# A change to a kernel

A Trainium2 kernel in Tile for eight cores. Each change is traced through the code before it is run; then its result is given, and at the end why.

## The inputs

From the reference program:

~~~python
kernel_name = 'mk_seq_postln_d2_jaxref_r8_8f603c'
~~~

The reference program's inputs, by name, type and shape, before any split over the cores:

~~~text
L0_attn_hidden_states: bfloat16 [16, 256, 128]
L0_attn_q_a: bfloat16 [16, 128, 64]
L0_attn_q_b: bfloat16 [16, 64, 8]
L0_attn_k_a: bfloat16 [16, 128, 64]
L0_attn_k_b: bfloat16 [16, 64, 8]
L0_attn_v_w: bfloat16 [128, 128]
L0_attn_v_b: bfloat16 [128]
L0_attn_o_w: bfloat16 [128, 128]
L0_attn_o_b: bfloat16 [128]
L0_ffn_w1_w: bfloat16 [512, 128]
L0_ffn_w1_s: bfloat16 [512]
L0_ffn_w2_w: bfloat16 [512, 128]
L0_ffn_w2_s: bfloat16 [512]
L0_ffn_h1_w: bfloat16 [512, 512]
L0_ffn_h1_s: bfloat16 [512]
L0_ffn_h2_w: bfloat16 [512, 512]
L0_ffn_h2_s: bfloat16 [512]
L0_ffn_w3_w: bfloat16 [128, 512]
L0_ffn_w3_s: bfloat16 [128]
L1_attn_W_qkv: bfloat16 [128, 384]
L1_attn_b_qkv: bfloat16 [384]
L1_attn_W_out: bfloat16 [128, 128]
L1_attn_b_out: bfloat16 [128]
L1_ffn_gate_W: bfloat16 [8, 128]
L1_ffn_gate_b: bfloat16 [8]
L1_ffn_wi_W: bfloat16 [512, 128]
L1_ffn_wi_b: bfloat16 [512]
L1_ffn_wo_W: bfloat16 [128, 512]
L1_ffn_wo_b: bfloat16 [128]
L1_ffn_lora_A: bfloat16 [8, 4, 128]
L1_ffn_lora_B: bfloat16 [8, 512, 4]
~~~

## The kernel

This version passes the check below.

~~~python
from contextlib import ExitStack
from concourse import bass, mybir
from concourse.masks import make_identity
F32 = mybir.dt.float32
BF = mybir.dt.bfloat16
I32 = mybir.dt.int32
ACT = mybir.ActivationFunctionType
ALU = mybir.AluOpType
AX = mybir.AxisListType
H = 16
P = 128
def input_shard_spec():
    return {"L0_attn_hidden_states": (("core_a", "core_b", "hbm"), None, None)}
def kernel(tc, ins, outs):
    nc = tc.nc
    out = outs[0]
    g = {k: v for k, v in ins.items()}
    nosync = mybir.DependencyInfo(mybir.DependencyClass.NoSync, mybir.DependencyReason.DATA)
    def after(a, b):
        if b is None:
            return
        tc.add_manual_dep(a.ins, b.ins.name, nosync, reason="issue order")
    with ExitStack() as es:
        const = es.enter_context(tc.sbuf_pool(name="const", bufs=1))
        ps = es.enter_context(tc.psum_pool(name="ps", bufs=3))
        wk = es.enter_context(tc.sbuf_pool(name="wk", bufs=2))
        mode = {"safe": False}
        def ms_tile(shape, dt, name):
            if mode["safe"]:
                return ps.tile(shape, dt, name=name, tag="sc", bufs=2)
            return ps.tile(shape, dt, name=name, tag="ms")
        def po_tile():
            if mode["safe"]:
                return ps.tile([P, 2, H, 9], F32, name="po", tag="sc", bufs=2)
            return ps.tile([P, 2, H, 9], F32, name="po", tag="po", bufs=1)
        def wt(shape, dt, name, tag=None, bufs=2):
            tag = tag or name
            if mode["safe"]:
                return wk.tile(shape, dt, name=name, tag="f_" + tag.replace("km1", "km0"), bufs=1)
            return wk.tile(shape, dt, name=name, tag=tag, bufs=bufs)
        def sc_tile(shape, dt, name):
            return ps.tile(shape, dt, name=name, tag="sc", bufs=2)
        x = g["L0_attn_hidden_states"]
        xf = x[:, :, :].rearrange("s t d -> (s t) d")
        xt = const.tile([P, 4, P], BF, name="xtok")
        nc.scalar.dma_start(out=xt[:], in_=xf.rearrange("(i p) d -> p i d", p=P))
        def a_load(nm):
            t = const.tile([P, 1, 1024], BF, name=nm + "aT")
            v = g[f"L0_attn_{nm}_a"][:, :, :].rearrange("h (c par) r -> (h c) (par r)", par=2)
            nc.sync.dma_start_transpose(out=t[:], in_=v)
            return t
        aT = {"k": a_load("k"), "q": a_load("q")}
        bn = const.tile([32, 512], BF, name="bn")
        nc.gpsimd.dma_start(out=bn[16:32, :], in_=g["L0_attn_k_b"][:, :, :].rearrange("h r e -> h (r e)"))
        nc.gpsimd.dma_start(out=bn[0:16, :], in_=g["L0_attn_q_b"][:, :, :].rearrange("h r e -> h (r e)"))
        vwn = const.tile([P, P], BF, name="vwn")
        nc.scalar.dma_start(out=vwn[:], in_=g["L0_attn_v_w"][:, :])
        def load_T(name, rows, cols):
            nb = cols // 128
            t = const.tile([P, nb, rows], BF, name=name + "_T")
            nc.sync.dma_start_transpose(out=t[:], in_=g[name][:, :])
            return t
        def bload(name, n):
            t = const.tile([P, n], BF, name=name + "_b")
            nc.gpsimd.dma_start(out=t[:], in_=g[name][:].partition_broadcast(P))
            return t
        def sload(shape, src, name):
            t = const.tile(shape, BF, name=name)
            nc.sync.dma_start(out=t[:], in_=src)
            return t
        w1T = load_T("L0_ffn_w1_w", 512, 128)
        w2T = load_T("L0_ffn_w2_w", 512, 128)
        h1T = load_T("L0_ffn_h1_w", 512, 512)
        owT = load_T("L0_attn_o_w", 128, 128)
        h2T = load_T("L0_ffn_h2_w", 512, 512)
        w3T = load_T("L0_ffn_w3_w", 128, 512)
        vb0 = sload([P, 1], g["L0_attn_v_b"][:].rearrange("(p o) -> p o", o=1), "vb0")
        ob0 = sload([1, P], g["L0_attn_o_b"][:].rearrange("(o n) -> o n", o=1), "ob0")
        wqkv = sload([P, 384], g["L1_attn_W_qkv"][:, :], "wqkv")
        bq1 = sload([P, 3], g["L1_attn_b_qkv"][:].rearrange("(c p) -> p c", p=P), "bq1")
        wout = sload([P, P], g["L1_attn_W_out"][:, :], "wout")
        bo1 = sload([1, P], g["L1_attn_b_out"][:].rearrange("(o n) -> o n", o=1), "bo1")
        bwo = sload([1, P], g["L1_ffn_wo_b"][:].rearrange("(o n) -> o n", o=1), "bwo")
        wiT = load_T("L1_ffn_wi_W", 512, 128)
        woT = load_T("L1_ffn_wo_W", 128, 512)
        gw = sload([8, P], g["L1_ffn_gate_W"][:, :], "gw")
        la = sload([32, P], g["L1_ffn_lora_A"][:, :, :].rearrange("e r d -> (e r) d"), "la")
        lbn = sload([8, 512, 4], g["L1_ffn_lora_B"][:, :, :], "lbn")
        wib = sload([8, 512], g["L1_ffn_wi_b"][:].partition_broadcast(8), "wib")
        ident = const.tile([P, P], BF, name="ident")
        make_identity(nc, ident[:])
        warm = const.tile([P, 1], F32, name="warm")
        nc.vector.memset(warm[:], 0.0)
        nc.scalar.activation(out=warm[:], in_=warm[:], func=ACT.Exp)
        w1s = bload("L0_ffn_w1_s", 512)
        w2s = bload("L0_ffn_w2_s", 512)
        h1s = bload("L0_ffn_h1_s", 512)
        h2s = bload("L0_ffn_h2_s", 512)
        w3s = bload("L0_ffn_w3_s", 128)
        gbias = bload("L1_ffn_gate_b", 8)
        mask = const.tile([P, H], F32, name="mask")
        nc.vector.tensor_reduce(out=mask[:], in_=ident[:].rearrange("p (h e) -> p h e", h=H), axis=AX.X, op=ALU.add)
        mhalf = const.tile([P, 2], F32, name="mhalf")
        nc.vector.memset(mhalf[:], -0.5)
        ones = const.tile([P, P], BF, name="ones")
        nc.vector.memset(ones[:], 1.0)
        vaug = {}
        for l in range(2):
            for s in range(2):
                t = const.tile([P, 2, H, 9], BF, name=f"vaug{l}{s}")
                nc.gpsimd.memset(t[:], 1.0)
                vaug[l, s] = t
        def dtransp(o, i):
            v = i.rearrange("p (c par) -> p par c", par=2)
            for par in range(2):
                nc.tensor.transpose(out=o[64 * par:64 * par + 64, :], in_=v[:, par, :], identity=ident[:])
        b2 = const.tile([P, 32, 2, 8], BF, name="b2")
        nc.vector.memset(b2[:], 0.0)
        pb = ms_tile([P, 8, 32], BF, "pb")
        for e in range(8):
            src = bn[:].rearrange("h (r e) -> h e r", e=8)[:, e, :]
            for par in range(2):
                nc.tensor.transpose(out=pb[64 * par:64 * par + 64, e, :], in_=src, identity=ident[0:32, 0:32])
        for par in range(2):
            r = slice(64 * par, 64 * par + 64)
            nc.vector.tensor_copy(out=b2[r, :, par, :], in_=pb[r].rearrange("r e c -> r c e"))
        wfold = {nm: const.tile([P, P], BF, name=nm + "fold") for nm in "kq"}
        def fold(nm, eng):
            pw = sc_tile([64, H, 2, 8], F32, "pw")
            off = 16 if nm == "k" else 0
            for h in range(H):
                nc.tensor.matmul(out=pw[:, h], lhsT=aT[nm][:, 0, h * 64:h * 64 + 64], rhs=b2[:, off + h],
                                 start=True, stop=True)
            for par in range(2):
                eng(out=wfold[nm][64 * par:64 * par + 64, :].rearrange("c (h e) -> c h e", h=H), in_=pw[:, :, par, :])
        fold("k", nc.vector.tensor_copy)
        xT = const.tile([P, 512], BF, name="xT0")
        for s in range(2):
            px = ms_tile([P, 2, P], BF, "px")
            for i in range(2):
                dtransp(px[:, i, :], xt[:, 2 * s + i, :])
            (nc.vector.tensor_copy if s == 0 else nc.scalar.copy)(
                out=xT[:, 256 * s:256 * s + 256], in_=px[:].rearrange("p i t -> p (i t)"))
            if s == 0:
                fold("q", nc.scalar.copy)
        vwT = const.tile([P, P], BF, name="vwT")
        def prep_v():
            pvw = ms_tile([P, P], BF, "pvw")
            dtransp(pvw[:], vwn[:])
            nc.scalar.copy(out=vwT[:], in_=pvw[:])
        bq1f = const.tile([P, 3], F32, name="bq1f")
        isE = float(1.0 / (128.0 ** 0.5))
        am = {}
        for s in range(2):
            am[s] = const.tile([P, 2, P], BF, name=f"am{s}")
        LB = const.tile([P, 512], BF, name="LB")
        GA = const.tile([P, 40], BF, name="GA")
        ewt = const.tile([P, 8], F32, name="ewt")
        crow = {}
        fin = {s: const.tile([P, 2, P], BF, name=f"fin{s}") for s in range(2)}
        every = {s: const.tile([P, 8, 2 * P], BF, name=f"every{s}") for s in range(2)}
        pin = {}
        def const_row(name, b, vcol=None, w=None, vscale=1.0, pe=None, dve=None):
            t = const.tile([P, P], BF, name=name)
            nc.gpsimd.memset(t[:], 0.0)
            if vcol is None:
                after(nc.vector.tensor_copy(out=t[0:1, :], in_=b[:]), dve)
            else:
                pr = ms_tile([1, P], F32, "pr")
                after(nc.tensor.matmul(out=pr[:], lhsT=vcol, rhs=w, start=True, stop=True), pe)
                after(nc.vector.scalar_tensor_tensor(out=t[0:1, :], in0=pr[:], scalar=vscale, in1=b[:],
                                                     op0=ALU.mult, op1=ALU.add), dve)
            crow[name] = t
        def scale_w(wT, nb, n, sc_, behind):
            i = nc.vector.tensor_tensor(out=wT[:], in0=wT[:], in1=sc_[:].unsqueeze(1).to_broadcast([P, nb, n]),
                                        op=ALU.mult)
            after(i, behind)
            return i
        def prep_l0():
            i = scale_w(w1T, 1, 512, w1s, pin["qkv01"])
            i = scale_w(w2T, 1, 512, w2s, i)
            scale_w(h1T, 4, 512, h1s, i)
        def prep_l0b():
            const_row("c0", ob0, vb0[:], owT[:, 0, :], pe=pin["pv"], dve=pin["y00"])
            i = scale_w(h2T, 4, 512, h2s, pin["y00"])
            scale_w(w3T, 4, 128, w3s, i)
        def prep_l1():
            pe, dve = pin["pe"], pin["dve"]
            after(nc.vector.tensor_copy(out=bq1f[:], in_=bq1[:]), dve)
            const_row("c1", bo1, bq1[:, 2:3], wout[:], isE, pe=pe, dve=dve)
            const_row("cwo", bwo, dve=dve)
            pg = ms_tile([P, 40], BF, "pg")
            after(nc.tensor.transpose(out=pg[:, 0:8], in_=gw[:], identity=ident[0:8, 0:8]), pe)
            after(nc.tensor.transpose(out=pg[:, 8:40], in_=la[:], identity=ident[0:32, 0:32]), pe)
            nc.vector.tensor_copy(out=GA[:, 0:8], in_=pg[:, 0:8])
            nc.vector.tensor_copy(out=GA[:, 8:40].rearrange("p (r e) -> p r e", r=4),
                                  in_=pg[:, 8:40].rearrange("p (e r) -> p r e", r=4))
            nc.gpsimd.memset(LB[:], 0.0)
            after(nc.gpsimd.tensor_copy(out=LB[32:40, :], in_=wib[:]), pin["pool"])
            pl = ms_tile([32, 512], F32, "plb")
            for r in range(4):
                sel = const.tile([8, 32], BF, name=f"sel{r}")
                nc.gpsimd.memset(sel[:], 0.0)
                nc.gpsimd.tensor_copy(out=sel[:, r * 8:(r + 1) * 8], in_=ident[0:8, 0:8])
                after(nc.tensor.matmul(out=pl[:], lhsT=sel[:], rhs=lbn[:, :, r], start=(r == 0), stop=(r == 3)), pe)
            nc.vector.tensor_copy(out=LB[0:32, :], in_=pl[:])
            for e in range(8):
                nc.gpsimd.memset(ewt[:, e:e + 1], float(8 - e))
            for s in range(2):
                nc.gpsimd.memset(am[s][:], 0.0)
        def even_odd(xTs):
            return xTs.rearrange("d (p b) -> d b p", b=2)
        def qkv(l, s, xTs, fast=False):
            q = wt([P, 256], BF, "qT", tag=f"qT{s}")
            km = wt([P, H, 256], BF, "km", tag=f"km{s}", bufs=1)
            wq = wfold["q"][:] if l == 0 else wqkv[:, 0:128]
            wkk = wfold["k"][:] if l == 0 else wqkv[:, 128:256]
            wv = vwT[:] if l == 0 else wqkv[:, 256:384]
            xq = xTs if l == 0 else even_odd(xTs)
            pk = ms_tile([P, 256], F32, "pk")
            pq = ms_tile([P, 256], F32, "pq")
            nc.tensor.matmul(out=pk[:], lhsT=wkk, rhs=xTs, start=True, stop=True)
            nc.tensor.matmul(out=pq[:] if l == 0 else pq[:].rearrange("p (b t) -> p b t", b=2), lhsT=wq, rhs=xq,
                             start=True, stop=True)
            k = wt([P, 256], BF, "kT", tag=f"kT{s}")
            if l == 0:
                nc.vector.tensor_copy(out=k[:], in_=pk[:])
                (nc.scalar.copy if fast else nc.vector.tensor_copy)(out=q[:], in_=pq[:])
            else:
                nc.vector.tensor_scalar_add(k[:], pk[:], bq1f[:, 1:2])
                nc.vector.tensor_scalar_add(q[:], pq[:], bq1f[:, 0:1])
            for h in range(H):
                nc.vector.tensor_scalar_mul(km[:, h, :], k[:], mask[:, h:h + 1])
                if fast and h == 3:
                    prep_v()
            pv = ms_tile([P, 2, P], F32, "pvv")
            for b in range(2):
                nc.tensor.matmul(out=pv[:, b, :], lhsT=xTs[:, b * P:(b + 1) * P], rhs=wv, start=True, stop=True)
            va = vaug[l, s]
            vo = va[:, :, :, 0:8]
            vi = pv[:].rearrange("p b (h e) -> p b h e", h=H)
            for b in range(2):
                if l == 0:
                    pin["qkv01"] = nc.vector.tensor_copy(out=vo[:, b], in_=vi[:, b])
                else:
                    nc.vector.tensor_scalar_mul(vo[:, b], vi[:, b], isE)
            return q, km, va
        SC = {0: float(1.0 / (8.0 ** 0.5)), 1: 1.0}
        def attn(l, s, qkm, res):
            q, km, va = qkm
            po = po_tile()
            w = 384 if l == 0 else 512
            for c in range(8):
                sc = sc_tile([P, 2, 512], F32, "sc")
                pr = wt([P, 2, 512], BF, "pr", tag="prob", bufs=6)
                for b in range(2):
                    h = 2 * c + b
                    nc.tensor.matmul(out=sc[:, b, 0:256], lhsT=km[:, h, 0:128], rhs=q[:], start=True, stop=True)
                    if l == 0:
                        nc.tensor.matmul(out=sc[:, b, 256:384], lhsT=km[:, h, 128:256], rhs=q[:, 128:256],
                                         start=True, stop=True)
                    else:
                        nc.tensor.matmul(out=sc[:, b, 256:512], lhsT=km[:, h, 128:256], rhs=q[:],
                                         start=True, stop=True)
                ex = nc.scalar.activation(out=pr[:, :, 0:w], in_=sc[:, :, 0:w], func=ACT.Exp, scale=SC[l])
                if "exp_after" in pin:
                    after(ex, pin.pop("exp_after"))
                pin["last_exp"] = ex
                if l == 0:
                    dg = pr[:].rearrange("p b (u t) -> p b u t", u=4)[:, :, 0:3:2, :]
                    nc.gpsimd.affine_select(out=dg, in_=dg, pattern=[[0, 2], [0, 2], [1, 128]],
                                            compare_op=ALU.is_ge, fill=0.0, base=0, channel_multiplier=-1)
                for b in range(2):
                    h = 2 * c + b
                    if l == 0:
                        nc.tensor.matmul(out=po[:, 0, h, :], lhsT=pr[:, b, 0:128], rhs=va[:, 0, h, :],
                                         start=True, stop=True)
                        nc.tensor.matmul(out=po[:, 1, h, :], lhsT=pr[:, b, 128:256], rhs=va[:, 0, h, :],
                                         start=True, stop=False)
                        pin["pv"] = nc.tensor.matmul(out=po[:, 1, h, :], lhsT=pr[:, b, 256:384], rhs=va[:, 1, h, :],
                                                     start=False, stop=True)
                    else:
                        for qb in range(2):
                            for kb in range(2):
                                o = kb * 256 + qb * 128
                                nc.tensor.matmul(out=po[:, qb, h, :], lhsT=pr[:, b, o:o + 128], rhs=va[:, kb, h, :],
                                                 start=(kb == 0), stop=(kb == 1))
                yield
            res.append(normalize(l, s, po, True))
        def normalize(l, s, po, checked):
            rec = wt([P, 2, H], F32, "rec", tag="rec")
            nc.vector.reciprocal(out=rec[:], in_=po[:, :, :, 8])
            y = wt([P, 2, P], BF, "y", tag="y")
            for qb in range(2):
                pin[f"y{l}{s}"] = nc.vector.tensor_tensor(
                    out=y[:, qb, :].rearrange("p (h e) -> p h e", h=H), in0=po[:, qb, :, 0:8],
                                        in1=rec[:, qb, :].unsqueeze(2).to_broadcast([P, H, 8]), op=ALU.mult)
            if checked:
                ok = okt[s]
                lo = wt([P, 2 * H], F32, "lo", tag="lo")
                r = rec[:].rearrange("p b h -> p (b h)")
                nc.vector.tensor_scalar(out=lo[:], in0=r, scalar1=1e25, scalar2=None, op0=ALU.is_le)
                nc.vector.scalar_tensor_tensor(out=ok[:, l, :], in0=r, scalar=1e-27, in1=lo[:],
                                               op0=ALU.is_ge, op1=ALU.mult)
            return y
        okt = {s: const.tile([P, 2, 2 * H], BF, name=f"okt{s}") for s in range(2)}
        def attn_safe(l, s, qkm):
            q, km, va = qkm
            po = po_tile()
            for h in range(H):
                for qb in range(2):
                    pss = ms_tile([P, 256], F32, "pss")
                    nc.tensor.matmul(out=pss[:], lhsT=q[:, qb * P:(qb + 1) * P], rhs=km[:, h, :],
                                     start=True, stop=True)
                    sb = wt([P, 256], F32, "sb", tag="sb")
                    nc.vector.tensor_copy(out=sb[:], in_=pss[:])
                    if l == 0:
                        nc.gpsimd.affine_select(out=sb[:], in_=sb[:], pattern=[[-1, 256]], compare_op=ALU.is_ge,
                                                fill=-3.0e38, base=qb * P, channel_multiplier=1)
                    mx = wt([P, 1], F32, "smx", tag="smx")
                    nc.vector.tensor_reduce(out=mx[:], in_=sb[:], axis=AX.X, op=ALU.max)
                    nc.vector.tensor_scalar_mul(mx[:], mx[:], -SC[l])
                    pr = wt([P, 256], BF, "spr", tag="spr")
                    nc.scalar.activation(out=pr[:], in_=sb[:], func=ACT.Exp, scale=SC[l], bias=mx[:])
                    pt = ms_tile([P, 2, P], BF, "spt")
                    for kb in range(2):
                        nc.tensor.transpose(out=pt[:, kb, :], in_=pr[:, kb * P:(kb + 1) * P], identity=ident[:])
                    pT = wt([P, 2, P], BF, "spT", tag="spT")
                    nc.vector.tensor_copy(out=pT[:], in_=pt[:])
                    for kb in range(2):
                        nc.tensor.matmul(out=po[:, qb, h, :], lhsT=pT[:, kb, :], rhs=va[:, kb, h, :],
                                         start=(kb == 0), stop=(kb == 1))
            return normalize(l, s, po, False)
        def transp(y, tag):
            pt = ms_tile([P, 2, P], BF, "ptr")
            for b in range(2):
                nc.tensor.transpose(out=pt[:, b, :], in_=y[:, b, :], identity=ident[:])
            o = wt([P, 256], BF, "oT", tag=tag)
            nc.vector.tensor_copy(out=o[:], in_=pt[:].rearrange("p b t -> p (b t)"))
            return o
        def resid(pp, res_tok=None, res_T=None, cr=None):
            if res_tok is not None:
                nc.tensor.matmul(out=pp[:], lhsT=ident[:], rhs=res_tok, start=True, stop=False)
            else:
                for b in range(2):
                    nc.tensor.matmul(out=pp[:, b, :], lhsT=res_T[:, b, :], rhs=ident[:], start=(b == 0), stop=False)
            if cr is not None:
                nc.tensor.matmul(out=pp[:], lhsT=ones[:], rhs=cr[:].unsqueeze(1).to_broadcast([P, 2, P]),
                                 start=False, stop=False)
        def ln(pp, xn):
            st = wt([P, 2, 6], F32, "st", tag="st")
            mv = wt([P, 2, 2], F32, "mv", tag="mv")
            for b in range(2):
                nc.vector.bn_stats(out=st[:, b, :], in_=pp[:, b, :])
                nc.vector.bn_aggr(out=mv[:, b, :], in_=st[:, b, :])
            ve = wt([P, 2], F32, "ve", tag="ve")
            nc.vector.tensor_scalar_add(ve[:], mv[:, :, 1], 1e-5)
            rs = wt([P, 2], F32, "rs", tag="rs")
            i = nc.gpsimd.tensor_tensor(out=rs[:], in0=ve[:], in1=mhalf[:], op=ALU.pow)
            pin["pool"] = i
            for b in range(2):
                pin["dve"] = nc.vector.tensor_scalar(out=xn[:, b, :], in0=pp[:, b, :], scalar1=mv[:, b, 0:1],
                                                     scalar2=rs[:, b:b + 1], op0=ALU.subtract, op1=ALU.mult)
            return i
        def proj_ln(y, w, cr, xn, res_tok=None, res_T=None):
            pp = ms_tile([P, 2, P], F32, "pp")
            resid(pp, res_tok, res_T, cr)
            yT = transp(y, "yT")
            for b in range(2):
                pin["pe"] = nc.tensor.matmul(out=pp[:, b, :], lhsT=yT[:, b * P:(b + 1) * P], rhs=w,
                                             start=False, stop=(b == 1))
            return ln(pp, xn)
        def ffn0(xTs, res, xn, s, fast):
            h = wt([P, 4, 256], BF, "h0", tag="h0")
            for hf in range(2):
                u1 = ms_tile([P, 2, 256], F32, "u1")
                u2 = ms_tile([P, 2, 256], F32, "u2")
                for m in range(2):
                    mt = hf * 2 + m
                    nc.tensor.matmul(out=u1[:, m, :], lhsT=w1T[:, 0, mt * P:(mt + 1) * P], rhs=xTs, start=True, stop=True)
                for m in range(2):
                    mt = hf * 2 + m
                    nc.tensor.matmul(out=u2[:, m, :], lhsT=w2T[:, 0, mt * P:(mt + 1) * P], rhs=xTs, start=True, stop=True)
                th = wt([P, 2, 256], F32, "th", tag="th")
                t = nc.scalar.activation(out=th[:], in_=u1[:], func=ACT.Tanh, scale=0.5)
                if fast and s == 0 and hf == 0:
                    pin["tanh0"] = t
                v = wt([P, 2, 256], F32, "v", tag="v")
                nc.vector.scalar_tensor_tensor(out=v[:], in0=th[:], scalar=1.0, in1=u2[:], op0=ALU.add, op1=ALU.mult)
                nc.vector.scalar_tensor_tensor(out=h[:, 2 * hf:2 * hf + 2, :], in0=v[:], scalar=0.5, in1=u1[:],
                                               op0=ALU.mult, op1=ALU.mult)
            for wT, tg in ((h1T, "h1"), (h2T, "h2")):
                hn = wt([P, 4, 256], BF, name=tg, tag=tg)
                for hf in range(2):
                    u = ms_tile([P, 2, 256], F32, "u")
                    for m in range(2):
                        mt = hf * 2 + m
                        for kt in range(4):
                            nc.tensor.matmul(out=u[:, m, :], lhsT=wT[:, kt, mt * P:(mt + 1) * P], rhs=h[:, kt, :],
                                             start=(kt == 0), stop=(kt == 3))
                    ge = nc.scalar.activation(out=hn[:, 2 * hf:2 * hf + 2, :], in_=u[:], func=ACT.Gelu)
                    if fast:
                        if "gelu_after" in pin:
                            after(ge, pin.pop("gelu_after"))
                        pin["last_gelu"] = ge
                h = hn
            pp = ms_tile([P, 2, P], F32, "pp")
            resid(pp, res)
            for b in range(2):
                for kt in range(4):
                    nc.tensor.matmul(out=pp[:, b, :], lhsT=h[:, kt, b * P:(b + 1) * P], rhs=w3T[:, kt, :],
                                     start=False, stop=(b == 1 and kt == 3))
            return ln(pp, xn)
        def ffn1(s, xTs, res, xn):
            pl = ms_tile([P, 2, 40], F32, "plg")
            for b in range(2):
                nc.tensor.matmul(out=pl[:, b, :], lhsT=xTs[:, b * P:(b + 1) * P], rhs=GA[:], start=True, stop=True)
            lg = wt([P, 2, 8], F32, "lg", tag="lg")
            nc.vector.tensor_tensor(out=lg[:], in0=pl[:, :, 0:8], in1=gbias[:].unsqueeze(1).to_broadcast([P, 2, 8]), op=ALU.add)
            mx = wt([P, 2], F32, "mx", tag="mx")
            nc.vector.tensor_reduce(out=mx[:], in_=lg[:], axis=AX.X, op=ALU.max)
            eq = wt([P, 2, 8], F32, "eq", tag="eq")
            nc.vector.tensor_tensor(out=eq[:], in0=lg[:], in1=mx[:].unsqueeze(2).to_broadcast([P, 2, 8]), op=ALU.is_ge)
            nc.vector.tensor_tensor(out=eq[:], in0=eq[:], in1=ewt[:].unsqueeze(1).to_broadcast([P, 2, 8]), op=ALU.mult)
            m2 = wt([P, 2], F32, "m2", tag="m2")
            nc.vector.tensor_reduce(out=m2[:], in_=eq[:], axis=AX.X, op=ALU.max)
            a = am[s]
            nc.vector.tensor_tensor(out=a[:, :, 32:40], in0=eq[:], in1=m2[:].unsqueeze(2).to_broadcast([P, 2, 8]), op=ALU.is_equal)
            for b in range(2):
                nc.vector.tensor_tensor(out=a[:, b, 0:32].rearrange("p (r e) -> p r e", r=4),
                                        in0=pl[:, b, 8:40].rearrange("p (r e) -> p r e", r=4),
                                        in1=a[:, b, 32:40].unsqueeze(1).to_broadcast([P, 4, 8]), op=ALU.mult)
            aT_ = transp(a, "aT")
            h = wt([P, 4, 256], BF, "hr", tag="hr")
            for hf in range(2):
                u = ms_tile([P, 2, 256], F32, "u")
                for m in range(2):
                    ms_ = slice((hf * 2 + m) * P, (hf * 2 + m + 1) * P)
                    nc.tensor.matmul(out=u[:, m, :], lhsT=wiT[:, 0, ms_], rhs=xTs, start=True, stop=False)
                    nc.tensor.matmul(out=u[:, m, :], lhsT=LB[:, ms_], rhs=aT_[:], start=False, stop=True)
                if hf == 0 or s == 0:
                    nc.vector.tensor_scalar_max(h[:, 2 * hf:2 * hf + 2, :], u[:], 0.0)
                else:
                    nc.scalar.activation(out=h[:, 2 * hf:2 * hf + 2, :], in_=u[:], func=ACT.Relu)
            pp = ms_tile([P, 2, P], F32, "pp")
            resid(pp, res, None, crow["cwo"])
            for b in range(2):
                for kt in range(4):
                    nc.tensor.matmul(out=pp[:, b, :], lhsT=h[:, kt, b * P:(b + 1) * P], rhs=woT[:, kt, :],
                                     start=False, stop=(b == 1 and kt == 3))
            return ln(pp, xn)
        def xs(s):
            return xT[:, s * 256:(s + 1) * 256]
        def run(gen, at=None):
            for n, _ in enumerate(gen):
                if at and n in at:
                    at[n]()
        def post0(s, y, fast=True):
            x1 = wt([P, 2, P], BF, "x1", tag=f"x1{s}")
            p = proj_ln(y, owT[:, 0, :], crow["c0"], x1, res_tok=xt[:, 2 * s:2 * s + 2, :])
            x1T = transp(x1, f"xTa{s}")
            x2 = wt([P, 2, P], BF, "x2", tag=f"x2{s}")
            ffn0(x1T[:], x1[:], x2, s, fast)
            return transp(x2, f"xTb{s}"), p
        def post1(s, y, x2T):
            x3 = wt([P, 2, P], BF, "x3", tag=f"x3{s}")
            proj_ln(y, wout[:], crow["c1"], x3, res_T=even_odd(x2T[:]))
            x3T = transp(x3, f"xTc{s}")
            return ffn1(s, x3T[:], x3[:], fin[s])
        def guard(s):
            pk = ms_tile([1, 2 * 2 * H], F32, "pok")
            nc.tensor.matmul(out=pk[:], lhsT=ones[:, 0:1], rhs=okt[s][:].rearrange("p l r -> p (l r)"),
                             start=True, stop=True)
            cf = wt([1, 1], F32, "cf", tag="cf")
            nc.vector.tensor_reduce(out=cf[:], in_=pk[:], axis=AX.X, op=ALU.add)
            ci = wt([1, 1], I32, "ci", tag="ci")
            nc.vector.tensor_copy(out=ci[:], in_=cf[:])
            good = nc.values_load(ci[0:1, 0:1], engines=[mybir.EngineType.PE, mybir.EngineType.Activation,
                                                         mybir.EngineType.DVE, mybir.EngineType.Pool],
                                  min_val=0, max_val=P * 4 * H)
            mode["safe"] = True
            with tc.If(good < P * 4 * H):
                q0 = qkv(0, s, xs(s))
                y = attn_safe(0, s, q0)
                x2T, _ = post0(s, y, False)
                q1 = qkv(1, s, x2T[:])
                y = attn_safe(1, s, q1)
                post1(s, y, x2T)
            mode["safe"] = False
        of = out[:, :, :].rearrange("(r s) (p b) d -> s p r (b d)", s=2, b=2)
        def send(s, first):
            with tc.collective(replica_groups=[list(range(8))], shared_outs=[every[s][:]], sems=1) as cc:
                after(cc_sig(cc), first)
                inc = cc.remote_dma_broadcast_einops(every[s][:], fin[s][:].rearrange("p b d -> p (b d)"),
                                                     remote_sem=cc.sems[0], repeat="R p f -> S p R f")
                cc.wait_inc(cc.sems[0], inc, acquire=[every[s][:]])
            for k in range(2):
                eng = nc.sync if k == 0 else nc.scalar
                eng.dma_start(out=of[s][:, 4 * k:4 * k + 4], in_=every[s][:, 4 * k:4 * k + 4, :])
        class cc_sig:
            def __init__(self, cc):
                self.ins = cc.barrier_signals[0]
        q00 = qkv(0, 0, xs(0), fast=True)
        ys = {}
        box = {}
        def q01():
            box["q"] = qkv(0, 1, xs(1))
        r = []
        run(attn(0, 0, q00, r), {1: q01, 4: prep_l0})
        prep_l0b()
        run(attn(0, 1, box["q"], r))
        pin["gelu_after"] = pin["last_exp"]
        x2T0, p0 = post0(0, r[0])
        after(pin["last_gelu"], pin["tanh0"])
        x2T1, p1 = post0(1, r[1])
        prep_l1()
        pin["exp_after"] = pin["last_gelu"]
        r = []
        q10 = qkv(1, 0, x2T0[:])
        run(attn(1, 0, q10, r))
        q11 = qkv(1, 1, x2T1[:])
        run(attn(1, 1, q11, r))
        z0 = post1(0, r[0], x2T0)
        guard(0)
        send(0, p1)
        z1 = post1(1, r[1], x2T1)
        guard(1)
        send(1, z0)
~~~

## The check

Each version is built for the chip and then run in the instruction-level simulator with its race detector on. The run must end, and the outputs must be finite and agree with the reference within bounds. A version can fail by a data race, a semaphore race, a deadlock, NaN or inf, wrong values, a read of memory that it has not written, or a refusal by the build. The simulator fills memory that was never written with NaN and refuses most reads of bytes that still belong to an earlier tile. Tile gives a tile its slot at its first write; tiles of one tag take their slots in the order in which the code first writes them, while other ready work may be reordered; a deadlock over slots is found when the kernel is built. The race detector takes semaphore waits and drains, with what follows from them, as order. Queue order serves between TensorE's matmuls and transposes, except in the row-tile case below; on another engine it does not order a compute instruction's write after an earlier compute instruction's read, whatever the distance. It also counts as data races, when nothing orders them, two engines on one PSUM bank and 32-partition quadrant, reads included; two matmuls from different row tiles of one tiling mode into one bank and quadrant; and two Pool instructions in which different Q7 cores both read or both write the same 16 partitions, the cores being counted from each operand's start partition. A wait on an engine's compute instruction covers its earlier compute instructions. Most reads of SBUF or PSUM bytes last written under another tensor's name are refused, padding included.

## Change 1, to the kernel above

~~~diff
--- before.py
+++ after.py
@@ -22,7 +22,7 @@
         tc.add_manual_dep(a.ins, b.ins.name, nosync, reason="issue order")
     with ExitStack() as es:
         const = es.enter_context(tc.sbuf_pool(name="const", bufs=1))
-        ps = es.enter_context(tc.psum_pool(name="ps", bufs=3))
+        ps = es.enter_context(tc.psum_pool(name="ps", bufs=4))
         wk = es.enter_context(tc.sbuf_pool(name="wk", bufs=2))
         mode = {"safe": False}
         def ms_tile(shape, dt, name):
@@ -32,7 +32,7 @@
         def po_tile():
             if mode["safe"]:
                 return ps.tile([P, 2, H, 9], F32, name="po", tag="sc", bufs=2)
-            return ps.tile([P, 2, H, 9], F32, name="po", tag="po", bufs=1)
+            return ps.tile([P, 2, H, 9], F32, name="po", tag="ms")
         def wt(shape, dt, name, tag=None, bufs=2):
             tag = tag or name
             if mode["safe"]:
@@ -43,6 +43,9 @@
         x = g["L0_attn_hidden_states"]
         xf = x[:, :, :].rearrange("s t d -> (s t) d")
         xt = const.tile([P, 4, P], BF, name="xtok")
+        bn = {nm: const.tile([H, 512], BF, name=f"bn{nm}") for nm in "kq"}
+        for nm in "kq":
+            nc.scalar.dma_start(out=bn[nm][:], in_=g[f"L0_attn_{nm}_b"][:, :, :].rearrange("h r e -> h (r e)"))
         nc.scalar.dma_start(out=xt[:], in_=xf.rearrange("(i p) d -> p i d", p=P))
         def a_load(nm):
             t = const.tile([P, 1, 1024], BF, name=nm + "aT")
@@ -50,11 +53,8 @@
             nc.sync.dma_start_transpose(out=t[:], in_=v)
             return t
         aT = {"k": a_load("k"), "q": a_load("q")}
-        bn = const.tile([32, 512], BF, name="bn")
-        nc.gpsimd.dma_start(out=bn[16:32, :], in_=g["L0_attn_k_b"][:, :, :].rearrange("h r e -> h (r e)"))
-        nc.gpsimd.dma_start(out=bn[0:16, :], in_=g["L0_attn_q_b"][:, :, :].rearrange("h r e -> h (r e)"))
         vwn = const.tile([P, P], BF, name="vwn")
-        nc.scalar.dma_start(out=vwn[:], in_=g["L0_attn_v_w"][:, :])
+        nc.sync.dma_start(out=vwn[:], in_=g["L0_attn_v_w"][:, :])
         def load_T(name, rows, cols):
             nb = cols // 128
             t = const.tile([P, nb, rows], BF, name=name + "_T")
@@ -97,7 +97,8 @@
         h1s = bload("L0_ffn_h1_s", 512)
         h2s = bload("L0_ffn_h2_s", 512)
         w3s = bload("L0_ffn_w3_s", 128)
-        gbias = bload("L1_ffn_gate_b", 8)
+        gbr = const.tile([1, 8], BF, name="gbr")
+        nc.gpsimd.dma_start(out=gbr[:], in_=g["L1_ffn_gate_b"][:].rearrange("(o n) -> o n", o=1))
         mask = const.tile([P, H], F32, name="mask")
         nc.vector.tensor_reduce(out=mask[:], in_=ident[:].rearrange("p (h e) -> p h e", h=H), axis=AX.X, op=ALU.add)
         mhalf = const.tile([P, 2], F32, name="mhalf")
@@ -114,36 +115,38 @@
             v = i.rearrange("p (c par) -> p par c", par=2)
             for par in range(2):
                 nc.tensor.transpose(out=o[64 * par:64 * par + 64, :], in_=v[:, par, :], identity=ident[:])
-        b2 = const.tile([P, 32, 2, 8], BF, name="b2")
-        nc.vector.memset(b2[:], 0.0)
-        pb = ms_tile([P, 8, 32], BF, "pb")
-        for e in range(8):
-            src = bn[:].rearrange("h (r e) -> h e r", e=8)[:, e, :]
+        wfold = {nm: const.tile([P, P], BF, name=nm + "fold") for nm in "kq"}
+        b2 = {nm: const.tile([P, H, 2, 8], BF, name="b2" + nm) for nm in "kq"}
+        def prep_b(nm):
+            nc.vector.memset(b2[nm][:], 0.0)
+            pb = ms_tile([P, 8, H], BF, "pb")
+            for e in range(8):
+                src = bn[nm][:].rearrange("h (r e) -> h e r", e=8)[:, e, :]
+                for par in range(2):
+                    nc.tensor.transpose(out=pb[64 * par:64 * par + 64, e, :], in_=src, identity=ident[0:H, 0:H])
             for par in range(2):
-                nc.tensor.transpose(out=pb[64 * par:64 * par + 64, e, :], in_=src, identity=ident[0:32, 0:32])
-        for par in range(2):
-            r = slice(64 * par, 64 * par + 64)
-            nc.vector.tensor_copy(out=b2[r, :, par, :], in_=pb[r].rearrange("r e c -> r c e"))
-        wfold = {nm: const.tile([P, P], BF, name=nm + "fold") for nm in "kq"}
-        def fold(nm, eng):
+                r = slice(64 * par, 64 * par + 64)
+                (nc.vector.tensor_copy if par == 0 else nc.scalar.copy)(
+                    out=b2[nm][r, :, par, :], in_=pb[r].rearrange("r e c -> r c e"))
+        def fold(nm):
             pw = sc_tile([64, H, 2, 8], F32, "pw")
-            off = 16 if nm == "k" else 0
             for h in range(H):
-                nc.tensor.matmul(out=pw[:, h], lhsT=aT[nm][:, 0, h * 64:h * 64 + 64], rhs=b2[:, off + h],
+                nc.tensor.matmul(out=pw[:, h], lhsT=aT[nm][:, 0, h * 64:h * 64 + 64], rhs=b2[nm][:, h],
                                  start=True, stop=True)
             for par in range(2):
-                eng(out=wfold[nm][64 * par:64 * par + 64, :].rearrange("c (h e) -> c h e", h=H), in_=pw[:, :, par, :])
-        fold("k", nc.vector.tensor_copy)
+                (nc.vector.tensor_copy if par == 0 else nc.scalar.copy)(
+                    out=wfold[nm][64 * par:64 * par + 64, :].rearrange("c (h e) -> c h e", h=H), in_=pw[:, :, par, :])
         xT = const.tile([P, 512], BF, name="xT0")
-        for s in range(2):
+        def prep_x(s):
             px = ms_tile([P, 2, P], BF, "px")
             for i in range(2):
                 dtransp(px[:, i, :], xt[:, 2 * s + i, :])
             (nc.vector.tensor_copy if s == 0 else nc.scalar.copy)(
                 out=xT[:, 256 * s:256 * s + 256], in_=px[:].rearrange("p i t -> p (i t)"))
-            if s == 0:
-                fold("q", nc.scalar.copy)
         vwT = const.tile([P, P], BF, name="vwT")
+        prep_b("k")
+        fold("k")
+        prep_x(0)
         def prep_v():
             pvw = ms_tile([P, P], BF, "pvw")
             dtransp(pvw[:], vwn[:])
@@ -155,6 +158,7 @@
             am[s] = const.tile([P, 2, P], BF, name=f"am{s}")
         LB = const.tile([P, 512], BF, name="LB")
         GA = const.tile([P, 40], BF, name="GA")
+        GB = const.tile([P, 40], BF, name="GB")
         ewt = const.tile([P, 8], F32, name="ewt")
         crow = {}
         fin = {s: const.tile([P, 2, P], BF, name=f"fin{s}") for s in range(2)}
@@ -185,7 +189,7 @@
             i = scale_w(h2T, 4, 512, h2s, pin["y00"])
             scale_w(w3T, 4, 128, w3s, i)
         def prep_l1():
-            pe, dve = pin["pe"], pin["dve"]
+            pe, dve = pin["pv"], pin["y01"]
             after(nc.vector.tensor_copy(out=bq1f[:], in_=bq1[:]), dve)
             const_row("c1", bo1, bq1[:, 2:3], wout[:], isE, pe=pe, dve=dve)
             const_row("cwo", bwo, dve=dve)
@@ -195,6 +199,8 @@
             nc.vector.tensor_copy(out=GA[:, 0:8], in_=pg[:, 0:8])
             nc.vector.tensor_copy(out=GA[:, 8:40].rearrange("p (r e) -> p r e", r=4),
                                   in_=pg[:, 8:40].rearrange("p (e r) -> p r e", r=4))
+            nc.gpsimd.memset(GB[:], 0.0)
+            after(nc.vector.tensor_copy(out=GB[0:1, 0:8], in_=gbr[:]), dve)
             nc.gpsimd.memset(LB[:], 0.0)
             after(nc.gpsimd.tensor_copy(out=LB[32:40, :], in_=wib[:]), pin["pool"])
             pl = ms_tile([32, 512], F32, "plb")
@@ -217,22 +223,33 @@
             wkk = wfold["k"][:] if l == 0 else wqkv[:, 128:256]
             wv = vwT[:] if l == 0 else wqkv[:, 256:384]
             xq = xTs if l == 0 else even_odd(xTs)
+            k = wt([P, 256], BF, "kT", tag=f"kT{s}")
             pk = ms_tile([P, 256], F32, "pk")
+            nc.tensor.matmul(out=pk[:], lhsT=wkk, rhs=xTs, start=True, stop=True)
+            if l == 0:
+                nc.vector.tensor_copy(out=k[:], in_=pk[:])
+            else:
+                nc.vector.tensor_scalar_add(k[:], pk[:], bq1f[:, 1:2])
+            if fast:
+                prep_b("q")
+                fold("q")
             pq = ms_tile([P, 256], F32, "pq")
-            nc.tensor.matmul(out=pk[:], lhsT=wkk, rhs=xTs, start=True, stop=True)
             nc.tensor.matmul(out=pq[:] if l == 0 else pq[:].rearrange("p (b t) -> p b t", b=2), lhsT=wq, rhs=xq,
                              start=True, stop=True)
-            k = wt([P, 256], BF, "kT", tag=f"kT{s}")
             if l == 0:
-                nc.vector.tensor_copy(out=k[:], in_=pk[:])
                 (nc.scalar.copy if fast else nc.vector.tensor_copy)(out=q[:], in_=pq[:])
             else:
-                nc.vector.tensor_scalar_add(k[:], pk[:], bq1f[:, 1:2])
                 nc.vector.tensor_scalar_add(q[:], pq[:], bq1f[:, 0:1])
-            for h in range(H):
-                nc.vector.tensor_scalar_mul(km[:, h, :], k[:], mask[:, h:h + 1])
-                if fast and h == 3:
-                    prep_v()
+            def kmask(h, eng=nc.vector):
+                eng.tensor_scalar_mul(km[:, h, :], k[:], mask[:, h:h + 1])
+            for h in range(4):
+                kmask(h)
+            if l == 1 and not mode["safe"]:
+                for h in range(8, H):
+                    kmask(h, nc.gpsimd)
+            if fast:
+                prep_v()
+                prep_x(1)
             pv = ms_tile([P, 2, P], F32, "pvv")
             for b in range(2):
                 nc.tensor.matmul(out=pv[:, b, :], lhsT=xTs[:, b * P:(b + 1) * P], rhs=wv, start=True, stop=True)
@@ -244,6 +261,8 @@
                     pin["qkv01"] = nc.vector.tensor_copy(out=vo[:, b], in_=vi[:, b])
                 else:
                     nc.vector.tensor_scalar_mul(vo[:, b], vi[:, b], isE)
+            for h in range(4, 8 if l == 1 and not mode["safe"] else H):
+                kmask(h)
             return q, km, va
         SC = {0: float(1.0 / (8.0 ** 0.5)), 1: 1.0}
         def attn(l, s, qkm, res):
@@ -370,11 +389,19 @@
                 pin["pe"] = nc.tensor.matmul(out=pp[:, b, :], lhsT=yT[:, b * P:(b + 1) * P], rhs=w,
                                              start=False, stop=(b == 1))
             return ln(pp, xn)
+        def u_tile(small):
+            if small:
+                return ms_tile([P, 2, 256], F32, "u")[:]
+            return sc_tile([P, 2, 256], F32, "u")[:]
         def ffn0(xTs, res, xn, s, fast):
             h = wt([P, 4, 256], BF, "h0", tag="h0")
             for hf in range(2):
-                u1 = ms_tile([P, 2, 256], F32, "u1")
-                u2 = ms_tile([P, 2, 256], F32, "u2")
+                if fast and s == 0:
+                    u1 = ms_tile([P, 2, 256], F32, "u1")
+                    u2 = ms_tile([P, 2, 256], F32, "u2")
+                else:
+                    u12 = sc_tile([P, 2, 2, 256], F32, "u12")
+                    u1, u2 = u12[:, 0], u12[:, 1]
                 for m in range(2):
                     mt = hf * 2 + m
                     nc.tensor.matmul(out=u1[:, m, :], lhsT=w1T[:, 0, mt * P:(mt + 1) * P], rhs=xTs, start=True, stop=True)
@@ -389,59 +416,66 @@
                 nc.vector.scalar_tensor_tensor(out=v[:], in0=th[:], scalar=1.0, in1=u2[:], op0=ALU.add, op1=ALU.mult)
                 nc.vector.scalar_tensor_tensor(out=h[:, 2 * hf:2 * hf + 2, :], in0=v[:], scalar=0.5, in1=u1[:],
                                                op0=ALU.mult, op1=ALU.mult)
+            yield
             for wT, tg in ((h1T, "h1"), (h2T, "h2")):
+                u = sc_tile([P, 4, 256], F32, "u")
                 hn = wt([P, 4, 256], BF, name=tg, tag=tg)
                 for hf in range(2):
-                    u = ms_tile([P, 2, 256], F32, "u")
                     for m in range(2):
                         mt = hf * 2 + m
                         for kt in range(4):
-                            nc.tensor.matmul(out=u[:, m, :], lhsT=wT[:, kt, mt * P:(mt + 1) * P], rhs=h[:, kt, :],
+                            nc.tensor.matmul(out=u[:, mt, :], lhsT=wT[:, kt, mt * P:(mt + 1) * P], rhs=h[:, kt, :],
                                              start=(kt == 0), stop=(kt == 3))
-                    ge = nc.scalar.activation(out=hn[:, 2 * hf:2 * hf + 2, :], in_=u[:], func=ACT.Gelu)
+                    ge = nc.scalar.activation(out=hn[:, 2 * hf:2 * hf + 2, :], in_=u[:, 2 * hf:2 * hf + 2, :],
+                                              func=ACT.Gelu)
                     if fast:
                         if "gelu_after" in pin:
                             after(ge, pin.pop("gelu_after"))
                         pin["last_gelu"] = ge
                 h = hn
+                yield
             pp = ms_tile([P, 2, P], F32, "pp")
             resid(pp, res)
             for b in range(2):
                 for kt in range(4):
                     nc.tensor.matmul(out=pp[:, b, :], lhsT=h[:, kt, b * P:(b + 1) * P], rhs=w3T[:, kt, :],
                                      start=False, stop=(b == 1 and kt == 3))
-            return ln(pp, xn)
+            ln(pp, xn)
         def ffn1(s, xTs, res, xn):
             pl = ms_tile([P, 2, 40], F32, "plg")
-            for b in range(2):
-                nc.tensor.matmul(out=pl[:, b, :], lhsT=xTs[:, b * P:(b + 1) * P], rhs=GA[:], start=True, stop=True)
-            lg = wt([P, 2, 8], F32, "lg", tag="lg")
-            nc.vector.tensor_tensor(out=lg[:], in0=pl[:, :, 0:8], in1=gbias[:].unsqueeze(1).to_broadcast([P, 2, 8]), op=ALU.add)
+            nc.tensor.matmul(out=pl[:], lhsT=ones[:], rhs=GB[:].unsqueeze(1).to_broadcast([P, 2, 40]),
+                             start=True, stop=False)
+            for b in range(2):
+                nc.tensor.matmul(out=pl[:, b, :], lhsT=xTs[:, b * P:(b + 1) * P], rhs=GA[:], start=False, stop=(b == 1))
             mx = wt([P, 2], F32, "mx", tag="mx")
-            nc.vector.tensor_reduce(out=mx[:], in_=lg[:], axis=AX.X, op=ALU.max)
+            nc.vector.tensor_reduce(out=mx[:], in_=pl[:, :, 0:8], axis=AX.X, op=ALU.max)
             eq = wt([P, 2, 8], F32, "eq", tag="eq")
-            nc.vector.tensor_tensor(out=eq[:], in0=lg[:], in1=mx[:].unsqueeze(2).to_broadcast([P, 2, 8]), op=ALU.is_ge)
-            nc.vector.tensor_tensor(out=eq[:], in0=eq[:], in1=ewt[:].unsqueeze(1).to_broadcast([P, 2, 8]), op=ALU.mult)
+            for b in range(2):
+                nc.vector.scalar_tensor_tensor(out=eq[:, b, :], in0=pl[:, b, 0:8], scalar=mx[:, b:b + 1], in1=ewt[:],
+                                               op0=ALU.is_ge, op1=ALU.mult)
             m2 = wt([P, 2], F32, "m2", tag="m2")
             nc.vector.tensor_reduce(out=m2[:], in_=eq[:], axis=AX.X, op=ALU.max)
             a = am[s]
-            nc.vector.tensor_tensor(out=a[:, :, 32:40], in0=eq[:], in1=m2[:].unsqueeze(2).to_broadcast([P, 2, 8]), op=ALU.is_equal)
-            for b in range(2):
-                nc.vector.tensor_tensor(out=a[:, b, 0:32].rearrange("p (r e) -> p r e", r=4),
-                                        in0=pl[:, b, 8:40].rearrange("p (r e) -> p r e", r=4),
-                                        in1=a[:, b, 32:40].unsqueeze(1).to_broadcast([P, 4, 8]), op=ALU.mult)
+            for b in range(2):
+                nc.vector.scalar_tensor_tensor(out=a[:, b, 0:32].rearrange("p (r e) -> p r e", r=4),
+                                               in0=eq[:, b, :].unsqueeze(1).to_broadcast([P, 4, 8]),
+                                               scalar=m2[:, b:b + 1],
+                                               in1=pl[:, b, 8:40].rearrange("p (r e) -> p r e", r=4),
+                                               op0=ALU.is_equal, op1=ALU.mult)
+            nc.vector.tensor_tensor(out=a[:, :, 32:40], in0=eq[:], in1=m2[:].unsqueeze(2).to_broadcast([P, 2, 8]),
+                                    op=ALU.is_equal)
             aT_ = transp(a, "aT")
             h = wt([P, 4, 256], BF, "hr", tag="hr")
             for hf in range(2):
-                u = ms_tile([P, 2, 256], F32, "u")
+                u = u_tile(s == 0)
                 for m in range(2):
                     ms_ = slice((hf * 2 + m) * P, (hf * 2 + m + 1) * P)
                     nc.tensor.matmul(out=u[:, m, :], lhsT=wiT[:, 0, ms_], rhs=xTs, start=True, stop=False)
                     nc.tensor.matmul(out=u[:, m, :], lhsT=LB[:, ms_], rhs=aT_[:], start=False, stop=True)
                 if hf == 0 or s == 0:
-                    nc.vector.tensor_scalar_max(h[:, 2 * hf:2 * hf + 2, :], u[:], 0.0)
+                    nc.vector.tensor_scalar_max(h[:, 2 * hf:2 * hf + 2, :], u, 0.0)
                 else:
-                    nc.scalar.activation(out=h[:, 2 * hf:2 * hf + 2, :], in_=u[:], func=ACT.Relu)
+                    nc.scalar.activation(out=h[:, 2 * hf:2 * hf + 2, :], in_=u, func=ACT.Relu)
             pp = ms_tile([P, 2, P], F32, "pp")
             resid(pp, res, None, crow["cwo"])
             for b in range(2):
@@ -451,17 +485,18 @@
             return ln(pp, xn)
         def xs(s):
             return xT[:, s * 256:(s + 1) * 256]
-        def run(gen, at=None):
-            for n, _ in enumerate(gen):
-                if at and n in at:
-                    at[n]()
-        def post0(s, y, fast=True):
+        def step(gen, n=1):
+            for _ in range(n):
+                next(gen, None)
+        def post0(s, y, res, fast=True):
             x1 = wt([P, 2, P], BF, "x1", tag=f"x1{s}")
-            p = proj_ln(y, owT[:, 0, :], crow["c0"], x1, res_tok=xt[:, 2 * s:2 * s + 2, :])
+            pin[f"x1{s}"] = proj_ln(y, owT[:, 0, :], crow["c0"], x1, res_tok=xt[:, 2 * s:2 * s + 2, :])
             x1T = transp(x1, f"xTa{s}")
+            yield
             x2 = wt([P, 2, P], BF, "x2", tag=f"x2{s}")
-            ffn0(x1T[:], x1[:], x2, s, fast)
-            return transp(x2, f"xTb{s}"), p
+            yield from ffn0(x1T[:], x1[:], x2, s, fast)
+            res.append(transp(x2, f"xTb{s}"))
+            yield
         def post1(s, y, x2T):
             x3 = wt([P, 2, P], BF, "x3", tag=f"x3{s}")
             proj_ln(y, wout[:], crow["c1"], x3, res_T=even_odd(x2T[:]))
@@ -482,7 +517,9 @@
             with tc.If(good < P * 4 * H):
                 q0 = qkv(0, s, xs(s))
                 y = attn_safe(0, s, q0)
-                x2T, _ = post0(s, y, False)
+                r = []
+                step(post0(s, y, r, False), 99)
+                x2T = r[0]
                 q1 = qkv(1, s, x2T[:])
                 y = attn_safe(1, s, q1)
                 post1(s, y, x2T)
@@ -500,29 +537,43 @@
         class cc_sig:
             def __init__(self, cc):
                 self.ins = cc.barrier_signals[0]
-        q00 = qkv(0, 0, xs(0), fast=True)
-        ys = {}
-        box = {}
-        def q01():
-            box["q"] = qkv(0, 1, xs(1))
-        r = []
-        run(attn(0, 0, q00, r), {1: q01, 4: prep_l0})
+        r, x2, z = [], {0: [], 1: []}, []
+        a00 = attn(0, 0, qkv(0, 0, xs(0), fast=True), r)
+        step(a00, 2)
+        q01 = qkv(0, 1, xs(1))
+        step(a00, 2)
+        prep_l0()
+        step(a00, 9)
+        a01 = attn(0, 1, q01, r)
+        step(a01, 3)
         prep_l0b()
-        run(attn(0, 1, box["q"], r))
+        p0 = post0(0, r[0], x2[0])
+        step(p0)
+        step(a01, 9)
         pin["gelu_after"] = pin["last_exp"]
-        x2T0, p0 = post0(0, r[0])
-        after(pin["last_gelu"], pin["tanh0"])
-        x2T1, p1 = post0(1, r[1])
+        step(p0)
+        p1 = post0(1, r[1], x2[1])
+        step(p1)
+        step(p0)
+        step(p1)
+        step(p0)
+        step(p1)
+        step(p0)
         prep_l1()
+        q10 = qkv(1, 0, x2[0][0][:])
+        step(p1)
         pin["exp_after"] = pin["last_gelu"]
-        r = []
-        q10 = qkv(1, 0, x2T0[:])
-        run(attn(1, 0, q10, r))
-        q11 = qkv(1, 1, x2T1[:])
-        run(attn(1, 1, q11, r))
-        z0 = post1(0, r[0], x2T0)
+        a10 = attn(1, 0, q10, z)
+        step(a10, 2)
+        step(p1)
+        q11 = qkv(1, 1, x2[1][0][:])
+        step(a10, 9)
+        a11 = attn(1, 1, q11, z)
+        step(a11, 3)
+        z0 = post1(0, z[0], x2[0][0])
+        step(a11, 9)
+        z1 = post1(1, z[1], x2[1][0])
         guard(0)
-        send(0, p1)
-        z1 = post1(1, r[1], x2T1)
+        send(0, z0)
         guard(1)
         send(1, z0)
~~~

### Trace

1. Hunks, in order.
   - PSUM pool default becomes 4, and `po` moves from its own tag to `ms`.
   - `bn` splits into two [16, 512] tiles loaded on the scalar queue. `vwn` moves to the sync queue.
   - `gbias` becomes the row `gbr` [1, 8].
   - `b2` splits per name into `prep_b`. `fold` shares its two copies between DVE and ACT. `prep_x` becomes a function.
   - A new `GB` [P, 40] carries the gate bias. `prep_l1` uses other pins.
   - `qkv` is reordered, and some `km` heads go to Pool.
   - `ffn0` becomes a generator using `sc` tiles, and `ffn1` gets a fused gate.
   - `post0` becomes a generator, the main schedule interleaves, and both sends follow `z0`.

2. PSUM space. `sc` is [P,2,512] F32, 4096 B or two banks, times 2 gives 4 banks. `ms` is one bank times 4. `po` is 2·16·9·4 = 1152 B and fits one bank. The sum is 8 of 8, and tag `po` no longer exists. The new `sc` users `u12` (2·2·256·4 = 4096 B) and `u` [P,4,256] (4096 B) fit the slot. SBUF grows by about 1 KiB, so no sum is needed.

3. `prep_b`. Each source is 16 partitions by 64 elements, the output is `pb[64*par:64*par+64, e, :]` with 16 columns, and the identity is `ident[0:H, 0:H]`. The BF outputs are runs of 16 elements starting at multiples of 32 B, so the Trainium skill's rule on 2-byte transposes writing pairs into aligned words is met. Rows start at partition 0 for all of them, so there is one row position. The memset of `b2[nm]` covers the other parity, and the two copies fill `[r, :, par, :]`. The readers are the fold matmuls, with `b2[nm][:, h]` of 2×8 columns. Every byte has a writer.

4. Could the DVE and ACT copies collide in PSUM? In `prep_b` they read partitions 0–63 and 64–127, which are different quadrants. In `fold` both read `pw[:, :, par, :]` on partitions 0–63 of one bank, which would collide if nothing ordered them. Both accesses belong to one tile, and any same-bank pair of two engines within a tensor gets a dependency with a semaphore. That closes it.

5. First `qkv`. `wq = wfold["q"][:]` is taken before `fold("q")`, but only as an address; `prep_b("q")` and `fold("q")` are traced before the `pq` matmul. `prep_v()` precedes the `pvv` matmuls. `prep_x(1)` writes columns 256–511 of `xT`, and `qkv(0, 1, xs(1))` comes two attention steps later. All are written before use.

6. Mask heads. In layer 0 and in safe mode: 0–3, then `range(4, H)`. In layer 1 fast: 0–3 on DVE, 8–15 on Pool, then 4–7 on DVE. All 16 are covered once. The Pool operands `km`, `k` and `mask` are in SBUF and start at partition 0, so core k touches only its own 16 partitions in each. Pool never reads the PSUM tile `pk`, because `k` was evacuated first. `km` has one buffer per s; `a00` has finished before `qkv(1,0)` and `a01` before `qkv(1,1)`, so the slot wait is on earlier code.

7. Generator counts. `attn` yields 8 times and normalizes on the ninth call: `a00` gets 2+2, then 9 calls finish it and append `r[0]`. `a01` gets 3, then finishes and appends `r[1]`. `post0` has five segments: projection; tanh half; h1; h2; final norm plus transpose. `p0` receives 1 before `a01` ends and then four more, so `x2[0][0]` exists before `qkv(1, 0, ...)`. `p1` receives three before that, a fourth before `exp_after`, and a fifth after two `a10` steps, so `x2[1][0]` exists before `q11`. `z[0]` exists after `step(a10, 9)` and `z[1]` after `step(a11, 9)`.

8. Pins. `prep_l0` needs `qkv01`, set by either first-layer call. `prep_l0b` needs `pv` and `y00`; `a00` is complete. `prep_l1` needs `pv`, `y01` and `pool`; `a01` and several `ln` calls are done. Each `after` points at an instruction earlier in code. The first gelu follows the last layer-0 exp; the first layer-1 exp follows `p1`'s h2 gelu, whose inputs do not involve `a10`. No cycle comes from the edges.

9. Can slots deadlock in `ms`? The longest holder is `po`. While `po01` is open, the code needs `pr`, then `pp` plus `ptr`: three. While `po10` is open: `pp`, `ptr`, then `pk`, `pq`, `pvv`. Each of these is evacuated by earlier-traced instructions. While `po11` is open, `post1(0)` needs `pp`+`ptr`, `plg`+`ptr`, then two `u` and `pp`; each `u` is drained by its relu before its slot is needed again. At most three others are held at once, and none waits on `po11` being finished. In `sc`, first writes alternate `u12`/`u` of `p0` and `p1` and then `a10` tiles; each is drained by tanh, gelu or exp with no need of a later `sc` tile.

10. Safe mode. `ms` tiles turn into `sc` with 2 slots. `pp`+`ptr` uses two, `po` with `pss` or `spt` uses two, and `u12` or `u` uses one at a time. `step(post0(s, y, r, False), 99)` runs entirely while `mode["safe"]` is true, so the tags are the `f_` ones. `r[0]` is filled.

11. `ffn0` banks. In `u12`, `u1` is bank 0 and `u2` bank 1. In `u`, tiles 0–1 share one bank and 2–3 the other; each kt chain finishes before the next `start`, so the bit clearing that the Trainium skill describes per bank harms no open sum. Gelu of half 0 reads bank 0 while matmuls write bank 1. The DVE operations take one PSUM tensor each.

12. Gate. `GB` is zeroed, and row 0 columns 0–7 come from `gbr`; `ones` transposed times `GB` gives the bias in every row, zero in columns 8–39. That matmul starts over all of `pl`, and the two `GA` matmuls accumulate. `mx` is a maximum of the same fp32 words then compared, so equality holds at the winner. `eq` is the weight of the winners, `m2` the largest; `(eq == m2) * pl[8:40]` in (r e) order equals the old product, and columns 32–39 get the one-hot. `scalar_tensor_tensor` has `pl` as its only PSUM tensor, with F32 pointer scalars. All inputs start in quadrant 0.

13. Sends. `z0` is the Pool power instruction that `ln` returns, traced before `guard(0)`; both barrier signals follow it. `fin[0]` and `fin[1]` are written by `post1` before their sends, with the guard in between. `every[s]` has no earlier reader, so a later signal only delays peers.

14. Weighing. No missing writer, bank overflow, slot cycle or ordering gap was found. The riskiest new access is the DVE/ACT pair on `pw` in `fold`, closed by the same-tensor bank dependency in step 4; next is `po` in the shared `ms` tag, closed by the count in step 9. The forecast is that it passes; the remaining doubt is in the build's slot search and the Pool multiply.

Verdict before the run: it passes the check (chance of passing: 83 in 100).

### Result

The version passed the check.

## Why change 1 passed

A near version read memory that it had not written, or went out of bounds:

~~~text
concourse.bass_interp.WorkerFailure: Worker process crashed during simulation: 1 (exit code 1), 2 (exit code 1), 3 (exit code 1), 4 (exit code 1), 5 (exit code 1), 6 (exit code 1), 7 (exit code 1), 8 (exit code 1)
Worker 1 raised RuntimeError: Attempt to read data for sbuf tensor bq1f_238 (id: 52) accessed memory that's uninitialized
(The other workers' errors are in this exception's `raised`, and on stderr.)
~~~

From that version to this one:

~~~diff
--- before.py
+++ after.py
@@ -560,9 +560,8 @@
         step(p1)
         step(p0)
-        pin["exp_after"] = None
+        prep_l1()
         q10 = qkv(1, 0, x2[0][0][:])
         step(p1)
         pin["exp_after"] = pin["last_gelu"]
-        prep_l1()
         a10 = attn(1, 0, q10, z)
         step(a10, 2)
~~~

The tightest place is the order of `prep_l1()` and `qkv(1, 0, ...)`. The change breaks `post0` into steps and rebuilds the schedule around them. `bq1f` has one writer, `tensor_copy(out=bq1f[:], in_=bq1[:])` inside `prep_l1`. Its first readers are in layer-1 `qkv`: `tensor_scalar_add(k[:], pk[:], bq1f[:, 1:2])`, then `bq1f[:, 0:1]` for `q`.

In this version `prep_l1()` stands directly before `q10 = qkv(1, 0, x2[0][0][:])`, so the write is traced first and Tile makes the reads wait for it. The manual `dve` edge, `pin["y01"]`, only places the copy after an instruction traced earlier.

The near version called `prep_l1()` after `q10` and had `pin["exp_after"] = None` in its place. There the reads were traced with no earlier write to depend on. The message names `bq1f_238` and uninitialized memory. It does not name the reading instruction; the `k` add is likely the first.

The deciding rule comes from the code and the message: Tile derives dependencies from traced order, so a reader traced ahead of the sole writer gets nothing to wait for. The kernel before the change also called `prep_l1()` before `q10`. The other tiles prepared there for later use (`GA`, `GB`, `LB`, `ewt`, `am`, and `c1` and `cwo` of `crow`) are used only by `post1`, later in both versions.

On a chip. No chip run of this version is shown, and a pass in the simulator leaves that open.

The trace in hindsight. The forecast was right, but the deciding order was not examined: for `prep_l1`, step 8 checks only the pins it needs, and no step names `bq1f` or its writer. Step 7 places `x2[0][0]` before `qkv(1, 0, ...)`, which holds.

Step 9 is false in "first writes alternate `u12`/`u` of `p0` and `p1`": `p0` is fast with s = 0, so its `u1` and `u2` are `ms` tiles, and only its two `u` tiles use `sc`. No `po` is open during that step, so the slot conclusion stands. The same sentence is also inexact in "drained by tanh": tanh reads only `u1`, and the last readers of `u12` are the two DVE `scalar_tensor_tensor` operations, which need no later `sc` tile either. The counts recomputed hold: 8 banks, five `post0` segments, nine `attn` calls.

The build's slot search and the Pool multiply, left in doubt in step 14, are settled for the check by the pass.

To carry over. When a change reorders calls of helpers that fill constant tiles, list each tile the helper writes and confirm that the helper is called before the first traced read, here `bq1f` in layer-1 `qkv`.
